# A change to a kernel

A Trainium2 kernel in raw Bass. Each change is traced through the code before it is run; then its result is given, and at the end why.

## The inputs

From the reference program:

~~~python
kernel_name = 'mk_gnn_resnorm_d2_gnn_r8_9f5202'
~~~

The reference program's inputs, by name, type and shape:

~~~text
x: float32 [6250, 128]
src: int32 [200000]
dst: int32 [200000]
edge_attr_128: float32 [200000, 128]
edge_weight: float32 [200000]
L0_gnn_W1: float32 [128, 128]
L0_gnn_b1: float32 [128]
L0_gnn_W2: float32 [128, 128]
L0_gnn_b2: float32 [128]
L0_gnn_W3: float32 [128, 128]
L0_gnn_b3: float32 [128]
L1_gnn_W1: float32 [128, 128]
L1_gnn_b1: float32 [128]
L1_gnn_W2: float32 [128, 128]
L1_gnn_b2: float32 [128]
L1_gnn_W3: float32 [128, 128]
L1_gnn_b3: float32 [128]
~~~

## The kernel

This version passes the check below. Parts that the changes do not touch are left out, as marked.

~~~python
import math
import numpy as np
import concourse.bass as bass
from concourse import mybir
from contextlib import ExitStack
F32 = mybir.dt.float32
BF16 = mybir.dt.bfloat16
F32R = mybir.dt.float32r
I32 = mybir.dt.int32
ALU = mybir.AluOpType
ACT = mybir.ActivationFunctionType
P = 128
N = 6250
E = 200000
D = 128
NT = -(-N // P)
# ... lines 17 to 20 left out
NB = -(-E // BLK)
EP = NB * BLK
CT = -(-(EP // P) // P)
GS = 10
IS = 7 * GS
IH = NT * IS
SB = 490
# ... lines 28 to 30 left out
ST = -(-S // P)
SP_ = ST * P
PARTS = 2
NG7 = 7
RING = 7
# ... lines 36 to 40 left out
PADNODE = 8191
SRCBITS = 13
CUTOFF = 5.0
# ... lines 44 to 48 left out
EPP = EP // P
KT = -(-EPP // P)
KR = EPP - (KT - 1) * P
KL = E - (P - 1) * EPP
# ... lines 53 to 60 left out
def gnn(nc, x, src, dst, edge_attr, edge_weight, w1, b1, w2, b2, w3, b3, v1, c1, v2, c2, v3, c3, out):
# ... lines 62 to 74 left out
    with outer:
        sb_in = lambda stack: (lambda name, shape, dt=F32: stack.enter_context(nc.sbuf_tensor(name, shape, dt)))
        sb = sb_in(outer)
        sem = lambda name: outer.enter_context(nc.semaphore(name))
        prep_sems = []
        def psem(name):
            prep_sems.append(nc.alloc_semaphore(name=name))
            return prep_sems[-1]
        ident = sb("ident", [P, P])
        iota_f = sb("iota_f", [P, P])
        pcol = sb("pcol", [P, 1])
        edge_src = sb("edge_src", [P, NB, C4], I32)
        edge_same = sb("edge_same", [P, NB, C4])
        edge_first = sb("edge_first", [P, NB, C4])
# ... lines 89 to 91 left out
        v1_sb, v2_sb = sb("v1_sb", [D, D]), sb("v2_sb", [D, D])
        c1_sb, c1_turned = sb("c1_sb", [D, 1]), sb("c1_turned", [D, 1])
        c1_over = sb("c1_over", [D, 1])
        c2_all = sb("c2_all", [P, BLK])
# ... lines 96 to 101 stand in the diff
        banks = [psum[:, 512 * i:512 * i + 512] for i in range(8)]
        x_sb = sb("x_sb", [P, NT, D])
# ... lines 104 to 108 left out
        AHEAD = RING - 2
        s_gin = [sem(f"s_granule_in{r}") for r in range(RING)]
# ... lines 111 to 133 stand in the diff
            rep_hi = sbt("rep_hi", [P, NT + 1], BF16)
            lo_t = sbt("lo_t", [P, SP_], BF16)
            hi_t = sbt("hi_t", [P, SP_, 2], BF16)
            RTILES = 9
            slots = gran[:].rearrange("p r i c -> p (r i c)")
            stage = slots[:, AHEAD * 7 * SB:RING * 7 * SB].rearrange("p (u t s) -> p u t s", u=2, t=NT)
# ... lines 140 to 153 left out
            chunk_no = sbt("chunk_no", [P, CT], I32)
# ... lines 155 to 162 left out
            kept = sbt("kept", [ST, P])
            row_sum = sbt("row_sum", [ST, P])
# ... lines 165 to 184 stand in the diff
            flat = lo_all
            first_hots = []
            for n, at in ((P, 0), (NT, P), (P, P + NT), (ST, 2 * P + NT)):
# ... lines 188 to 204 stand in the diff
            s_cnt, s_kt, s_kc, s_seg, s_tl, s_car, s_cc, s_ndr, s_nd, s_pair = (psem(n) for n in (
# ... lines 206 to 223 stand in the diff
                    whole = (EP // P) // P
                    rest = E // P - whole * P
                    with nc.allow_non_contiguous_dma(reason="first dst of every chunk and of every partition"):
                        sp.dma_start(fd_i[:, 0:whole], firsts[0:whole * P].rearrange("(t p) o -> p (t o)", p=P)
                                     ).then_inc(s_fd, 16)
# ... lines 229 to 258 stand in the diff
                                             stage[:, u % 2].rearrange("p (g h) s -> p g (h s)", g=NG7).unsqueeze(1)
                                             ).then_inc(s_pst[u % 2], 16)
                    sp.wait_ge(s_tf, len(fills))
                    for i in range(24, 28):
                        for u in range(4):
                            sp.wait_ge(s_ev, i * 28 + (4 + 7 * (u + 1)))
                            sp.dma_start(p_tiles[:, i * 4 + u:i * 4 + u + 1],
                                         stage[:, u % 2].rearrange("p (g h) s -> p g (h s)", g=NG7).unsqueeze(1)
                                         ).then_inc(s_pst[u % 2], 16)
# ... lines 268 to 272 left out
                    sp.wait_ge(s_pair, 1)
                    sp.dma_start(pair_d.rearrange("(r c) a -> r c a", c=P), pair[:]).then_inc(s_sml, 16)
# ... lines 275 to 293 stand in the diff
                            pool.indirect_dma_start(out=rows[:, j % 2, t - RB[j], :], out_offset=None, in_=pk_rows,
                                                    in_offset=bass.IndirectOffsetOnAxis(ap=chunk_i[:, t:t + 1], axis=0)
                                                    ).then_inc(s_row[j], 16)
                @block.vector
                def _(dve):
                    links = [0]
                    def link(ins):
                        links[0] += 1
                        ins.then_inc(s_link2, 1)
                        dve.wait_ge(s_link2, links[0])
                    nc.vector.memset(fd_i[:], PADNODE)
                    nc.vector.memset(e_dst[96:P, KL:EPP], PADNODE)
# ... lines 306 to 313 stand in the diff
                    nc.vector.memset(x_sb[:, NT - 1, :], 0.0).then_inc(s_xpad, 1)
                    dve.wait_ge(s_iota, 1)
                    nc.vector.tensor_copy(iota_f[:], iota_i)
                    link(nc.vector.tensor_copy(pcol[:], pcol_i[:]))
# ... lines 318 to 335 left out
                    dve.wait_ge(s_dst, 48)
                    link(nc.vector.tensor_scalar(e_pk, e_dst, SRCBITS, None, ALU.logical_shift_left))
                    dve.wait_ge(s_src, 48)
                    nc.vector.tensor_tensor(e_pk, e_pk, src_k, ALU.bitwise_or).then_inc(s_pk, 1)
                    dve.wait_ge(s_marks, 1)
                    nc.vector.tensor_copy(marks[:, 0:NT], banks[0][:, 0:NT])
                    nc.vector.tensor_copy(marks[:, NT:W2], banks[1][:, 0:ST]).then_inc(s_msb, 1)
                    dve.wait_ge(s_pre, 1)
                    nc.vector.tensor_tensor_scan(before[:, 0:NT], ones_f[:, 0:NT], banks[3][:, 0:NT], 0.0,
                                                 ALU.mult, ALU.add)
                    link(nc.vector.tensor_tensor_scan(before[:, NT:W2], ones_f[:, 0:ST], banks[3][:, NT:W2], 0.0,
                                                      ALU.mult, ALU.add))
                    link(nc.vector.tensor_tensor(upto[:], before[:], banks[2][:, 0:W2], ALU.add))
# ... lines 349 to 378 stand in the diff
                    nc.vector.tensor_scalar(strict[:], iota_f[0:ST, 0:ST], pcol[0:ST, 0:1], None, ALU.is_gt)
                    def hots(i, u):
                        r, at = u % 2, bass.ds(i * (4 * IS) + u * IS, IS)
                        lo_of = lo_t[:, at].rearrange("p (g s) -> p g s", g=7)
                        nc.vector.tensor_tensor(lo_hot[:, r], lo_of.unsqueeze(2).to_broadcast([P, 7, P, GS]),
                                                rep_lo[:].unsqueeze(1).to_broadcast([P, 7, P, GS]), ALU.is_equal)
                        pairs_of = (NT + 1) // 2
                        nc.vector.tensor_tensor(hi_hot[:, r].rearrange("p s (h a) -> p s h a", a=2),
                                                hi_t[:, at, :].unsqueeze(2).to_broadcast([P, IS, pairs_of, 2]),
                                                rep_hi[:].rearrange("p (h a) -> p h a", a=2).unsqueeze(1).to_broadcast(
                                                    [P, IS, pairs_of, 2]), ALU.is_equal).then_inc(s_hots, 1)
                    dve.sem_inc(s_fill, 14)
                    def read_rows(j):
                        a, b = RB[j], RB[j + 1]
                        n = b - a
                        dve.wait_ge(s_row[j], 16 * n)
                        if j:
                            dve.wait_ge(s_tf, fills_to[j - 1])
                            dve.wait_ge(s_lob, j)
                        row = rows[:, j % 2, 0:n, :]
                        link(nc.vector.tensor_scalar(edge_d[:, 0:n, :], row, SRCBITS, None,
                                                     ALU.arith_shift_right))
                        for t in range(a, b):
                            last = nc.vector.tensor_scalar(mine[:, t - a, :], edge_d[:, t - a, :], step_w[:, t:t + 1], 0.0,
                                                           ALU.is_equal, ALU.add, accum_out=cnt[:, t:t + 1])
                        link(last)
                        nc.vector.tensor_scalar(lo_i[:, 0:n, :], row, P - 1, None, ALU.bitwise_and
                                                ).then_inc(s_lo, 1)
                        link(nc.vector.tensor_scalar(hi_i[:, 0:n, :], row, 7, 63, ALU.arith_shift_right,
# ... lines 408 to 418 stand in the diff
                    def count_sums():
                        dve.wait_ge(s_kt, 1)
                        nc.vector.tensor_copy(kc[:], banks[4][0:ST, 0:2 * P].rearrange("r (a c) -> r a c", a=2)
# ... lines 422 to 427 left out
                    def carries():
                        dve.wait_ge(s_tl, 1)
                        nc.vector.tensor_copy(carry_c[:, 0:1], banks[6][0:ST, 0:1])
# ... lines 431 to 450 stand in the diff
                    nc.vector.tensor_scalar(pair[:, :, 0], row_sum[:], carry_c[:, 0:1], None, ALU.add)
                    nc.vector.scalar_tensor_tensor(pair[:, :, 1], kept[:], carry_c[:, 1:2], seg_sum[:], ALU.mult,
                                                   ALU.add).then_inc(s_pair, 1)
# ... lines 454 to 462 left out
                def _(act):
                    done = [0]
                    def tables(j):
                        n = RB[j + 1] - RB[j]
                        act.wait_ge(s_lo, j + 1)
                        if j:
                            act.wait_ge(s_tf, fills_to[j - 1])
                        nc.scalar.copy(lo_b[:, 0:n, :], lo_i[:, 0:n, :]).then_inc(s_lob, 1)
                        while done[0] < fills_to[j]:
                            f = done[0]
                            _, tab, a, b = fills[f]
                            act.wait_ge(s_tf, f + 1)
                            turned, n = banks[4 + f % TBANKS][:, 0:(b - a) * P], (b - a) * P
                            if tab == 0:
                                nc.scalar.copy(lo_t[:, a * P:b * P], turned).then_inc(s_te, 1)
                            else:
# ... lines 479 to 504 stand in the diff
                    act.wait_ge(s_recip, 1)
                    nc.scalar.activation(norm_src[:], norm_src[:], ACT.Sqrt)
                @block.tensor
                def _(pe):
# ... lines 509 to 516 left out
                    nc.tensor.matmul(banks[3][:, 0:W2], ones_f[:], marks[:], start=True, stop=True).then_inc(s_pre, 1)
                    pe.wait_ge(s_const, 1)
                    pe.wait_ge(s_wt, 48)
# ... lines 520 to 527 left out
                    def add_counts(r, g):
                        return nc.tensor.matmul(counts, ident_b[:], stage[:, r, :, g * GS:(g + 1) * GS],
                                                start=False, stop=False)
# ... lines 531 to 534 left out
                    def turn_tables(j):
                        pe.wait_ge(s_lob, j + 1)
                        pe.wait_ge(s_hib, j + 1)
                        while done[0] < fills_to[j]:
                            f = done[0]
                            _, tab, a, b = fills[f]
                            if f >= TBANKS:
                                pe.wait_ge(s_te, f - TBANKS + 1)
                            for t in range(a, b):
                                last = nc.tensor.matmul(banks[4 + f % TBANKS][:, (t - a) * P:(t - a + 1) * P],
                                                        (lo_b, hi_b)[tab][:, t - RB[j], :], ident_b[:],
                                                        start=True, stop=True)
                            last.then_inc(s_tf, 1)
                            done[0] += 1
                    def turn_counts():
                        pe.wait_ge(s_cnt, 1)
                        pe.wait_ge(s_te, len(fills))
                        nc.tensor.transpose(banks[4][0:ST, 0:P], marks[:, NT:W2], ident[:])
                        nc.tensor.transpose(banks[4][0:ST, P:2 * P], cnt[:], ident[:]).then_inc(s_kt, 1)
                    def ends_of_rows():
                        pe.wait_ge(s_seg, 1)
                        nc.tensor.matmul(banks[5][0:1, 0:ST], seg_sum[:, P - 1:P], ident[0:ST, 0:ST], start=True, stop=True)
                        nc.tensor.matmul(banks[5][0:1, ST:2 * ST], kept[:, P - 1:P], ident[0:ST, 0:ST], start=True, stop=True)
                        nc.tensor.matmul(banks[6][0:ST, 0:1], strict[:], row_sum[:, P - 1:P], start=True, stop=True
# ... lines 559 to 584 stand in the diff
                                     ).then_inc(s_cc, 1)
                    pe.wait_ge(s_ev, 4 + 7 * ITS)
                    for g in range(7):
                        add_counts(1, g)
                    nc.tensor.matmul(counts, zero_b[:], stage[:, 1, :, 0:GS], start=False, stop=True).then_inc(s_hist, 1)
        nc.clear_and_free_semaphores(prep_sems)
        nc.all_engine_barrier()
        with ExitStack() as ph:
# ... lines 593 to 598 left out
            x_again = sbt("x_again", [P, 2, 7, D])
# ... lines 600 to 607 left out
            b_all = [sbt(f"b_all{k}", [P, D]) for k in range(3)]
# ... lines 609 to 614 stand in the diff
            s_kn = [sem(f"s_kn_in{r}") for r in range(2)]
            s_gran, s_scan, s_scaled, s_z, s_zrow, s_ho = (sem(n) for n in (
                "s_granule_used", "s_block_scanned", "s_block_scaled", "s_times_w", "s_rows_biased", "s_h_copied"))
            s_hst = [sem(f"s_h_stored{r}") for r in range(2)]
            s_xg = [sem(f"s_x_gathered{q}") for q in range(NG7)]
            s_xl = sem("s_x_last_gathered")
            s_hm, s_p1, s_hp = (sem(n) for n in ("s_h_scaled", "s_part1", "s_part2"))
            s_pairs, s_link3, s_carry0 = sem("s_pairs_in"), sem("s_link3"), sem("s_carry_cleared")
            s_xr = [sem(f"s_x_again{r}") for r in range(2)]
            s_xz, s_ln, s_bn, s_rv, s_sd, s_x1, s_x1d = (sem(n) for n in (
# ... lines 625 to 641 left out
            class At:
# ... lines 643 to 652 left out
                def half(self):
# ... lines 654 to 666 left out
            with nc.Block() as block:
                @block.sync
                def _(sp):
                    col = lambda b: b.rearrange("(a b) -> a b", b=1)
                    def load_granule(i):
                        if i < 3 * BLOCKS * NG7:
# ... lines 673 to 675 left out
                                sp.wait_ge(s_wf, i - RING + 1)
# ... lines 677 to 682 stand in the diff
                            sp.dma_start(into, x[7 * q * P:(7 * q + 7) * P, :].rearrange("(t p) d -> p t d", p=P)
                                         ).then_inc(s_xr[q % 2], 16)
                        else:
# ... lines 686 to 688 left out
                            sp.dma_start(into[0:N - (NT - 1) * P, 6, :], x[(NT - 1) * P:N, :]).then_inc(s_xr[q % 2], 16)
# ... lines 690 to 692 left out
                    for r in range(2):
                        sp.wait_ge(s_pst[r], 16 * (ITS // 2 + 1))
# ... lines 695 to 706 left out
                    for n in range(3 * BLOCKS):
                        for g in range(NG7):
                            load_granule(NG7 * n + g + RING)
                            late_kn = n > BLOCKS and n % BLOCKS == 1
                            if g == (6 if late_kn else 3) and n + 1 < 3 * BLOCKS:
# ... lines 712 to 717 stand in the diff
                                        load_x_again(q)
                @block.gpsimd
                def _(pool):
                    pool.wait_ge(s_sml, 16 * 3)
                    for t in range(NT):
# ... lines 723 to 728 stand in the diff
                            stored = blocks_for(t)
# ... lines 730 to 737 left out
                def _(act):
                    def copy_h(k, m):
                        r = m.parity()
                        act.wait_ge(s_zrow, m.value(1, 1))
                        act.wait_ge(s_hst[r], m.half().value(32, 32))
                        nc.scalar.activation(h_out[:, r].rearrange("p t d -> p (t d)"), rbanks[r][:],
                                             ACT.Relu if k < 2 else ACT.Identity).then_inc(s_ho, 1)
# ... lines 745 to 870 left out
                def _(dve):
                    links = [0]
                    def link(ins):
                        links[0] += 1
                        ins.then_inc(s_link3, 1)
                        dve.wait_ge(s_link3, links[0])
# ... lines 877 to 895 left out
                    def scale_h(k, q):
# ... lines 897 to 899 left out
                        nc.vector.tensor_tensor(part, part, norm_src[:, 7 * q:7 * q + 7].unsqueeze(2).to_broadcast([P, 7, D]),
                                                ALU.mult).then_inc(s_hm, 1)
# ... lines 902 to 907 left out
                    def rest_h(k, q):
                        dve.wait_ge(s_p1, NG7 * k + q + 1)
                        nc.vector.tensor_tensor(hps[:, 7 * q:7 * q + 7, 1, :], x_sb[:, 7 * q:7 * q + 7, :],
                                                hps_f[:, 7 * q:7 * q + 7, 0, :], ALU.subtract).then_inc(s_hp, 1)
                    def last_rows():
                        dve.wait_ge(s_pairs, 16 * NT)
                        link(nc.vector.tensor_scalar(has_f[:], pairs[:, :, 1], 0.0, None, ALU.is_gt))
# ... lines 915 to 920 stand in the diff
                    dve.sem_inc(s_scan, 2)
# ... lines 922 to 925 left out
                    def layer_norm(i):
# ... lines 927 to 930 left out
                        nc.vector.tensor_tensor(x_sb[:, a:b, :], x_sb[:, a:b, :], x_again[:, q % 2, a - 7 * q:b - 7 * q],
                                                ALU.add).then_inc(s_ln, 1)
# ... lines 933 to 959 left out
                    for n in range(3 * BLOCKS):
# ... lines 961 to 969 left out
                        for g in range(NG7):
# ... lines 971 to 991 left out
                            elif k < 2 and b == BLOCKS - 1 and 1 <= g <= 5:
                                rest_h(k + 1, g - 1)
                            elif k == 2 and b in PARTS_AT and g == 2:
# ... lines 995 to 1000 stand in the diff
                            if n == 3 * BLOCKS - 2:
# ... lines 1002 to 1019 left out
        with ExitStack() as ph:
# ... lines 1021 to 1042 left out
            s_v, s_fac, s_row, s_run, s_link4 = (sem(n) for n in (
# ... lines 1044 to 1060 left out
            with nc.Block() as block:
# ... lines 1062 to 1117 left out
                def _(act):
# ... lines 1119 to 1148 left out
                    def rest2(f):
                        if 0 <= f < PAIRS:
# ... lines 1151 to 1154 left out
                            nc.scalar.activation(a2[:, f % V, 0:n], ps2[f % 2][:, 0:n], ACT.Relu, bias=soft_max[:],
                                                 scale=-1.0).then_inc(s_r2, 1)
# ... lines 1157 to 1224 left out
                def _(dve):
                    links = [0]
                    def link(ins):
                        links[0] += 1
                        ins.then_inc(s_link4, 1)
                        dve.wait_ge(s_link4, links[0])
# ... lines 1231 to 1459 left out
~~~

## The check

Each version is built for the chip and then run in the instruction-level simulator with its race detector on. The run must end, and the outputs must be finite and agree with the reference within bounds. A version can fail by a data race, a semaphore race, a deadlock, NaN or inf, wrong values, a read of memory that it has not written, or a refusal by the build. The simulator fills memory that was never written with NaN and refuses most reads of bytes that still belong to an earlier tile.

## Change 1, to the kernel above

~~~diff
--- before.py
+++ after.py
@@ -96,6 +96,7 @@
         fd_i = sb("fd_i", [P, CT], I32)
         part_same, part_new, part_one = sb("part_same", [P, 1]), sb("part_new", [P, 1]), sb("part_one", [P, 1])
         e_row = sb("e_row", [P, 1], I32)
+        e_next = sb("e_next", [P, 1], I32)
         s_fd = psem("s_first_in")
         center, halves, soft_max = sb("center", [P, 1]), sb("halves", [P, 1]), sb("soft_max", [P, 1])
         psum = outer.enter_context(nc.psum_tensor("psum", [P, 8 * 512], F32))
@@ -111,23 +112,24 @@
         s_pst = [sem(f"s_counts_stored{r}") for r in range(2)]
         s_sml = sem("s_small_stored")
         p_rows = p_d.rearrange("g p (b i) c -> g p b i c", i=7)
+        src_k = edge_src[:].rearrange("p b c -> p (b c)")
+        same_k = edge_same[:].rearrange("p b c -> p (b c)")
+        first_k = edge_first[:].rearrange("p b c -> p (b c)")
+        def load_edges(sp, tile, flat, signal):
+            sp.dma_start(tile[0:112], flat[0:112 * EPP].rearrange("(p k) -> p k", k=EPP)).then_inc(signal, 16)
+            sp.dma_start(tile[112:P - 1], flat[112 * EPP:(P - 1) * EPP].rearrange("(p k) -> p k", k=EPP)
+                         ).then_inc(signal, 16)
+            sp.dma_start(tile[P - 1:P, 0:KL], flat[(P - 1) * EPP:E].rearrange("(a k) -> a k", a=1)
+                         ).then_inc(signal, 16)
         with ExitStack() as ph:
             sbt = sb_in(ph)
             pcol_i = sbt("pcol_i", [P, 1], I32)
             ones_row = sbt("ones_row", [1, D])
-            e_next = sbt("e_next", [P, 1], I32)
-            e_same = sbt("e_same", [P, EPP])
-            half_pi = sbt("half_pi", [P, 1])
-            first_new = sbt("first_new", [P, 1])
-            all_same, goes_on = sbt("all_same", [P, 1]), sbt("goes_on", [P, 1])
-            at_row = sbt("at_row", [P, 1])
+            half_pi, cutoff, half = (sbt(n, [P, 1]) for n in ("minus_half_pi", "cutoff", "half"))
             s_pads, s_iota, s_const = psem("s_pads"), psem("s_iota"), psem("s_const")
             s_dst, s_src, s_next, s_wt = psem("s_dst_in"), psem("s_src_in"), psem("s_next_in"), psem("s_wt_in")
             s_pk, s_prep, s_wtt, s_wtc = psem("s_packed"), psem("s_prep_stored"), psem("s_wt_turned"), psem("s_wt_copied")
-            s_ang, s_sin = psem("s_ang"), psem("s_sin")
-            src_k = edge_src[:].rearrange("p b c -> p (b c)")
-            same_k = edge_same[:].rearrange("p b c -> p (b c)")
-            first_k = edge_first[:].rearrange("p b c -> p (b c)")
+            s_short, s_sin, s_halves = psem("s_short_of_cutoff"), psem("s_sin"), psem("s_halves")
             lo_hot = sbt("lo_hot", [P, 2, 7, P, GS], BF16)
             hi_hot = sbt("hi_hot", [P, 2, IS, NT + 1], BF16)
             rep_lo = sbt("rep_lo", [P, P, GS], BF16)
@@ -165,20 +167,21 @@
             tails = sbt("tails", [1, 2, ST])
             carry_r = sbt("carry_r", [1, ST + 1])
             carry_c = sbt("carry_c", [ST, 2])
-            RB = [-(-j * 16 * IS // P) for j in range(8)]
-            assert RB[7] <= ST
-            RB[7] = ST
+            SPLIT = (0, 1, 4, 8, 12, 16, 20, 24, 28)
+            GROUPS = len(SPLIT) - 1
+            LASTG = GROUPS - 1
+            RB = [-(-c * 4 * IS // P) for c in SPLIT]
+            assert RB[GROUPS] <= ST and max(b - a for a, b in zip(RB, RB[1:])) <= RTILES
+            RB[GROUPS] = ST
             lo_all = lo_hot[:].rearrange("p r g i s -> p (r g i s)")
             hi_all = hi_hot[:].rearrange("p r s h -> p (r s h)")
             FIRSTS = CT * (2 * P + NT + ST) + 1
             lent = lambda tile, start, n, dt: tile[:, start + 2 * EPP * n:start + 2 * EPP * (n + 1)].bitcast(dt)
-            assert FIRSTS % 2 == 0 and FIRSTS + 8 * EPP <= 14 * P * GS
-            e_in, number_k, e_ang = (lent(lo_all, FIRSTS, n, F32) for n in range(3))
-            iota_k = lent(lo_all, FIRSTS, 3, I32)
+            assert FIRSTS <= 14 * P * GS
             e_dst, e_pk = (lent(hi_all, 0, n, I32) for n in range(2))
-            assert RB[1] * P + 2 * EPP + 2 * KT * P <= SP_
-            e_wt = lent(lo_t, RB[1] * P, 0, F32)
-            wt_t = lo_t[:, RB[1] * P + 2 * EPP:RB[1] * P + 2 * EPP + 2 * KT * P].bitcast(F32).rearrange(
+            assert RB[2] * P + 2 * EPP + 2 * KT * P <= SP_
+            e_wt = lent(lo_t, RB[2] * P, 0, F32)
+            wt_t = lo_t[:, RB[2] * P + 2 * EPP:RB[2] * P + 2 * EPP + 2 * KT * P].bitcast(F32).rearrange(
                 "p (j k) -> p j k", k=P)
             iota_i = hi_all[:, 4 * EPP:4 * EPP + 2 * P].bitcast(I32)
             number_i = hi_all[:, 4 * EPP + 2 * P:4 * EPP + 2 * (P + ST)].bitcast(I32)
@@ -188,17 +191,17 @@
                 first_hots.append(flat[:, CT * at:CT * (at + n)].rearrange("p (c n) -> p c n", n=n))
             TBANKS = 3
             fills = []
-            for j in range(7):
+            for j in range(GROUPS):
                 for tab in range(2):
                     for a in range(RB[j], RB[j + 1], 4):
                         fills.append((j, tab, a, min(a + 4, RB[j + 1])))
-            fills_to = [sum(1 for f in fills if f[0] <= j) for j in range(7)]
+            fills_to = [sum(1 for f in fills if f[0] <= j) for j in range(GROUPS)]
             s_num, s_oh, s_marks, s_msb, s_pre = (psem(n) for n in (
                 "s_numbers", "s_first_hots", "s_marks", "s_marks_copied", "s_prefix"))
             s_chunk, s_link2, s_hots, s_sum, s_zero = (psem(n) for n in (
                 "s_chunk", "s_link2", "s_hots_ready", "s_counts_summed", "s_zeros"))
             s_hist, s_recip, s_xpad, s_xin = (psem(n) for n in ("s_hist", "s_recip", "s_x_padded", "s_x_in"))
-            s_row = [psem(f"s_rows_in{j}") for j in range(7)]
+            s_row = [psem(f"s_rows_in{j}") for j in range(GROUPS)]
             s_lo, s_lob, s_hib, s_tf, s_te = (psem(n) for n in (
                 "s_lo_ready", "s_lo_cast", "s_hi_cast", "s_table_filled", "s_table_copied"))
             s_fill, s_ev = psem("s_counts_filled"), psem("s_counts_copied")
@@ -206,18 +209,12 @@
                 "s_cnt", "s_kc_turned", "s_kc_copied", "s_segments", "s_tails", "s_carry", "s_carry_col",
                 "s_norm_recip", "s_norm", "s_pairs"))
             s_pks = psem("s_packed_stored")
-            parts_of = lambda j: ((4 * j, 4 * j + 1), (4 * j + 1, 4 * j + 4)) if j < 6 else (
-                (4 * j, 4 * j + 1), (4 * j + 1, 4 * j + 3), (4 * j + 3, 4 * j + 4))
+            parts_of = lambda j: ((SPLIT[j], SPLIT[j] + 1), (SPLIT[j] + 1, SPLIT[j + 1])) if j < LASTG else (
+                (SPLIT[j], SPLIT[j] + 1), (SPLIT[j] + 1, SPLIT[j] + 3), (SPLIT[j] + 3, SPLIT[j + 1]))
             counts = banks[7][:, 0:GS * NT]
             with nc.Block() as block:
                 @block.sync
                 def _(sp):
-                    def load(tile, flat, signal):
-                        sp.dma_start(tile[0:112], flat[0:112 * EPP].rearrange("(p k) -> p k", k=EPP)).then_inc(signal, 16)
-                        sp.dma_start(tile[112:P - 1], flat[112 * EPP:(P - 1) * EPP].rearrange("(p k) -> p k", k=EPP)
-                                     ).then_inc(signal, 16)
-                        sp.dma_start(tile[P - 1:P, 0:KL], flat[(P - 1) * EPP:E].rearrange("(a k) -> a k", a=1)
-                                     ).then_inc(signal, 16)
                     sp.wait_ge(s_pads, 1)
                     firsts = dst[0:(E // P) * P].rearrange("(c e) -> c e", e=P)[:, 0:1]
                     starts = dst[EPP:(P - 1) * EPP].rearrange("(p k) -> p k", k=EPP)[:, 0:1]
@@ -229,30 +226,33 @@
                         sp.dma_start(fd_i[0:rest, whole:CT], firsts[whole * P:E // P]).then_inc(s_fd, 16)
                         sp.dma_start(fd_i[rest:rest + 1, whole:CT], dst[(E // P) * P:(E // P) * P + 1].rearrange(
                             "(a b) -> a b", a=1)).then_inc(s_fd, 16)
-                    load(e_dst, dst, s_dst)
-                    load(src_k, src, s_src)
+                    load_edges(sp, e_dst, dst, s_dst)
+                    load_edges(sp, src_k, src, s_src)
                     with nc.allow_non_contiguous_dma(reason="first dst of every partition"):
                         sp.dma_start(e_next[0:112], starts[0:112]).then_inc(s_next, 16)
                         sp.dma_start(e_next[112:P - 2], starts[112:P - 2]).then_inc(s_next, 16)
                         sp.dma_start(e_next[P - 2:P - 1], dst[(P - 1) * EPP:(P - 1) * EPP + 1].rearrange(
                             "(a b) -> a b", a=1)).then_inc(s_next, 16)
-                    load(e_wt, edge_weight, s_wt)
+                    load_edges(sp, e_wt, edge_weight, s_wt)
                     sp.wait_ge(s_pk, 1)
                     sp.dma_start(pk_d.rearrange("(p k) -> p k", k=EPP), e_pk).then_inc(s_pks, 16)
                     sp.wait_ge(s_iota, 1)
                     sp.dma_start(run_d[ONES_ROW:ONES_ROW + 1, :], ones_row[:]).then_inc(s_prep, 16)
-                    sp.wait_ge(s_xpad, 1)
-                    sp.dma_start(x_sb[:, 0:NT - 1, :], x[0:(NT - 1) * P, :].rearrange("(t p) d -> p t d", p=P)
-                                 ).then_inc(s_xin, 16)
-                    sp.dma_start(x_sb[0:N - (NT - 1) * P, NT - 1, :], x[(NT - 1) * P:N, :]).then_inc(s_xin, 16)
                     sp.wait_ge(s_wtc, -(-KT // 4))
                     sp.dma_start(wt_d[0:(KT - 1) * P * P].rearrange("(j k p) -> k j p", k=P, p=P), wt_t[:, 0:KT - 1, :]
                                  ).then_inc(s_prep, 16)
                     sp.dma_start(wt_d[(KT - 1) * P * P:EP].rearrange("(k p) -> k p", p=P), wt_t[0:KR, KT - 1, :]
                                  ).then_inc(s_prep, 16)
                     p_tiles = p_d.rearrange("g p i c -> p i g c")
-                    for j in range(6):
-                        with sp.Fori(4 * j, 4 * j + 4) as i:
+                    sp.wait_ge(s_xpad, 1)
+                    for j in range(LASTG):
+                        if 2 <= j < 6:
+                            a, b = (j - 2) * 12, (j - 1) * 12
+                            sp.dma_start(x_sb[:, a:b, :], x[a * P:b * P, :].rearrange("(t p) d -> p t d", p=P)
+                                         ).then_inc(s_xin, 16)
+                        if j == 6:
+                            sp.dma_start(x_sb[0:N - (NT - 1) * P, NT - 1, :], x[(NT - 1) * P:N, :]).then_inc(s_xin, 16)
+                        with sp.Fori(SPLIT[j], SPLIT[j + 1]) as i:
                             for u in range(4):
                                 sp.wait_ge(s_ev, i * 28 + (4 + 7 * (u + 1)))
                                 sp.dma_start(p_tiles[:, bass.ds(i * 4 + u, 1)],
@@ -275,19 +275,18 @@
                     sp.wait_ge(s_nd, 1)
                     sp.dma_start(kn_d[1].rearrange("(r c) -> r c", c=P), norm_s[:]).then_inc(s_sml, 16)
                     sp.wait_ge(s_prep, 16 * 3)
-                    sp.wait_ge(s_xin, 32)
+                    sp.wait_ge(s_xin, 16 * 5)
                 @block.gpsimd
                 def _(pool):
                     nc.gpsimd.memset(ones_row[:], 1.0)
                     nc.gpsimd.iota(iota_i, [[1, P]], base=0, channel_multiplier=0)
                     nc.gpsimd.iota(pcol_i[:], [[1, 1]], base=0, channel_multiplier=1)
-                    nc.gpsimd.iota(chunk_no[:], [[P, CT]], base=0, channel_multiplier=1)
+                    nc.gpsimd.iota(chunk_no[:], [[P, CT]], base=0, channel_multiplier=1).then_inc(s_iota, 1)
                     nc.gpsimd.iota(number_i, [[P, ST]], base=0, channel_multiplier=1).then_inc(s_num, 1)
-                    nc.gpsimd.iota(iota_k, [[1, EPP]], base=0, channel_multiplier=0).then_inc(s_iota, 1)
                     pk_rows = pk_d.rearrange("(c e) -> c e", e=P)
                     pool.wait_ge(s_chunk, 1)
                     pool.wait_ge(s_pks, 16)
-                    for j in range(7):
+                    for j in range(GROUPS):
                         if j >= 2:
                             pool.wait_ge(s_hib, j - 1)
                         for t in range(RB[j], RB[j + 1]):
@@ -306,8 +305,9 @@
                     nc.vector.memset(src_k[96:P, KL:EPP], PADNODE)
                     nc.vector.memset(e_wt[96:P, KL:EPP], 0.0)
                     nc.vector.memset(e_next[:], -2).then_inc(s_pads, 1)
-                    nc.vector.memset(half_pi[:], math.pi / 2)
-                    nc.vector.memset(e_same[:, 0:1], 0.0)
+                    nc.vector.memset(half_pi[:], -math.pi / 2)
+                    nc.vector.memset(cutoff[:], CUTOFF)
+                    nc.vector.memset(half[:], 0.5).then_inc(s_halves, 1)
                     nc.vector.memset(ones_f[:], 1.0)
                     nc.vector.memset(zeros_r[:], 0.0)
                     nc.vector.memset(zero_b[:], 0.0)
@@ -349,30 +349,6 @@
                     nc.vector.tensor_copy(chunk_i[:], upto[:, NT:W2]).then_inc(s_chunk, 1)
                     nc.vector.tensor_tensor(step_w[:], number[:], upto[:, NT:W2], ALU.subtract)
                     nc.vector.tensor_tensor(last_i[:], number[:, 0:NT], upto[:, 0:NT], ALU.add)
-                    dve.wait_ge(s_wt, 48)
-                    nc.vector.tensor_scalar(e_ang, e_wt, CUTOFF, None, ALU.min).then_inc(s_ang, 1)
-                    nc.vector.tensor_scalar(e_in, e_wt, CUTOFF, None, ALU.is_lt)
-                    nc.vector.tensor_copy(number_k, iota_k)
-                    link(nc.vector.tensor_tensor(e_same[:, 1:EPP], e_dst[:, 1:EPP], e_dst[:, 0:EPP - 1], ALU.is_equal))
-                    for g in range(-(-KT // 4)):
-                        a, b = 4 * g, min(4 * g + 4, KT)
-                        dve.wait_ge(s_wtt, g + 1)
-                        n = P if b < KT else KR
-                        nc.vector.tensor_copy(wt_t[0:n, a:b, :], banks[4 + g % 3][0:n, 0:(b - a) * P].rearrange(
-                            "k (j p) -> k j p", p=P)).then_inc(s_wtc, 1)
-                    dve.wait_ge(s_pk, 1)
-                    nc.vector.tensor_scalar(src_k, src_k, float(N - 1), None, ALU.min)
-                    link(nc.vector.scalar_tensor_tensor(number_k[:, 1:EPP], e_same[:, 1:EPP], float(2 * 2048),
-                                                        number_k[:, 1:EPP], ALU.mult, ALU.add))
-                    link(nc.vector.tensor_reduce(first_new[:], number_k[:, 1:EPP], mybir.AxisListType.X, ALU.min))
-                    nc.vector.tensor_scalar(all_same[:], first_new[:], float(2 * 2048), None, ALU.is_ge)
-                    link(nc.vector.tensor_scalar(at_row[:], first_new[:], float(EPP), -1.0, ALU.min, ALU.add))
-                    nc.vector.scalar_tensor_tensor(e_row[:], pcol[:], float(EPP), at_row[:], ALU.mult, ALU.add)
-                    dve.wait_ge(s_next, 48)
-                    link(nc.vector.tensor_tensor(goes_on[:], e_next[:], e_dst[:, EPP - 1:EPP], ALU.is_equal))
-                    link(nc.vector.tensor_tensor(part_same[:], all_same[:], goes_on[:], ALU.mult))
-                    nc.vector.tensor_tensor(part_new[:], goes_on[:], part_same[:], ALU.subtract)
-                    nc.vector.tensor_scalar(part_one[:], goes_on[:], -1.0, 1.0, ALU.mult, ALU.add)
                     nc.vector.memset(stage[:, 1], 0.0).then_inc(s_zero, 1)
                     nc.vector.tensor_copy(rep_lo[:], iota_f[:].unsqueeze(2).to_broadcast([P, P, GS]))
                     nc.vector.tensor_scalar(rep_hi[:], iota_f[:, 0:NT + 1], 1.0, None, ALU.add)
@@ -408,11 +384,6 @@
                                                      ALU.bitwise_and))
                         nc.vector.scalar_tensor_tensor(hi_b[:, 0:n, :], hi_i[:, 0:n, :], 1.0, mine[:, 0:n, :],
                                                        ALU.add, ALU.mult).then_inc(s_hib, 1)
-                    dve.wait_ge(s_sin, 1)
-                    link(nc.vector.tensor_scalar(e_ang, e_ang, 0.5, 0.5, ALU.mult, ALU.add))
-                    link(nc.vector.tensor_tensor(e_ang, e_ang, e_in, ALU.mult))
-                    link(nc.vector.tensor_tensor(same_k, e_same[:], e_ang, ALU.mult))
-                    link(nc.vector.tensor_tensor(first_k, e_ang, same_k, ALU.subtract))
                     read_rows(0)
                     dve.wait_ge(s_pks, 16)
                     dve.wait_ge(s_prep, 16 * 3)
@@ -431,20 +402,26 @@
                         link(nc.vector.tensor_copy(tails[:], banks[5][0:1, 0:2 * ST].rearrange("o (a r) -> o a r", a=2)))
                         nc.vector.tensor_tensor_scan(carry_r[0:1, 1:ST + 1], tails[0:1, 1, :], tails[0:1, 0, :], 0.0,
                                                      ALU.mult, ALU.add).then_inc(s_car, 1)
-                    for j in range(7):
+                    dve.wait_ge(s_te, fills_to[0])
+                    for u in range(4):
+                        dve.wait_ge(s_fill, 7 * (u + 1))
+                        hots(0, u)
+                        if u == 1:
+                            read_rows(1)
+                    for j in range(1, GROUPS):
                         dve.wait_ge(s_te, fills_to[j])
                         for a, b in parts_of(j):
                             with dve.Fori(a, b) as i:
                                 for u in range(4):
                                     dve.wait_ge(s_fill, i * 28 + 7 * (u + 1))
                                     hots(i, u)
-                            if j < 6 and a == 4 * j:
+                            if j < LASTG and a == SPLIT[j]:
                                 read_rows(j + 1)
-                            if j == 5 and a == 4 * j:
+                            if j == LASTG - 1 and a == SPLIT[j]:
                                 nc.vector.memset(carry_r[0:1, 0:1], 0.0).then_inc(s_cnt, 1)
-                            if j == 5 and b == 4 * j + 4:
+                            if j == LASTG - 1 and b == SPLIT[j + 1]:
                                 count_sums()
-                            if j == 6 and b == 4 * j + 3:
+                            if j == LASTG and b == SPLIT[j] + 3:
                                 carries()
                     dve.wait_ge(s_cc, 1)
                     link(nc.vector.tensor_copy(carry_c[:, 1:2], banks[6][0:ST, 8:9]))
@@ -479,26 +456,43 @@
                                 nc.scalar.copy(hi_t[:, a * P:b * P, :], turned.unsqueeze(2).to_broadcast([P, n, 2])
                                                ).then_inc(s_te, 1)
                             done[0] += 1
-                    act.wait_ge(s_ang, 1)
-                    nc.scalar.activation(e_ang, e_ang, ACT.Sin, bias=half_pi[:], scale=-math.pi / CUTOFF
+                    act.wait_ge(s_halves, 1)
+                    for g in range(-(-KT // 4)):
+                        a, b = 4 * g, min(4 * g + 4, KT)
+                        act.wait_ge(s_wtt, g + 1)
+                        n = P if b < KT else KR
+                        nc.scalar.copy(wt_t[0:n, a:b, :], banks[4 + g % 3][0:n, 0:(b - a) * P].rearrange(
+                            "k (j p) -> k j p", p=P)).then_inc(s_wtc, 1)
+                    act.wait_ge(s_wt, 48)
+                    nc.scalar.activation(first_k, e_wt, ACT.Relu, bias=cutoff[:], scale=-1.0).then_inc(s_short, 1)
+                    act.wait_ge(s_short, 1)
+                    nc.scalar.activation(first_k, first_k, ACT.Sin, bias=half_pi[:], scale=math.pi / CUTOFF
                                          ).then_inc(s_sin, 1)
+                    act.wait_ge(s_sin, 1)
+                    nc.scalar.activation(first_k, first_k, ACT.Identity, bias=half[:], scale=0.5)
                     act.sem_inc(s_ev, 4)
                     for r in range(2):
                         act.sem_inc(s_pst[r], 16)
                     tables(0)
-                    for j in range(7):
+                    def copy_counts(i, u):
+                        act.wait_ge(s_pst[u % 2], i * 32 + 16 * (u // 2 + 1))
+                        for g in range(7):
+                            f = u * 7 + g
+                            act.wait_ge(s_fill, i * 28 + (f + 15))
+                            act.wait_ge(s_sum, i * 28 + (f + 1))
+                            nc.scalar.copy(stage[:, u % 2, :, g * GS:(g + 1) * GS],
+                                           banks[f % 4][:, 0:GS * NT].rearrange("p (s h) -> p h s", h=NT)
+                                           ).then_inc(s_ev, 1)
+                    for u in range(4):
+                        copy_counts(0, u)
+                        if u == 1:
+                            tables(1)
+                    for j in range(1, GROUPS):
                         for a, b in parts_of(j):
                             with act.Fori(a, b) as i:
                                 for u in range(4):
-                                    act.wait_ge(s_pst[u % 2], i * 32 + 16 * (u // 2 + 1))
-                                    for g in range(7):
-                                        f = u * 7 + g
-                                        act.wait_ge(s_fill, i * 28 + (f + 15))
-                                        act.wait_ge(s_sum, i * 28 + (f + 1))
-                                        nc.scalar.copy(stage[:, u % 2, :, g * GS:(g + 1) * GS],
-                                                       banks[f % 4][:, 0:GS * NT].rearrange("p (s h) -> p h s", h=NT)
-                                                       ).then_inc(s_ev, 1)
-                            if j < 6 and a == 4 * j:
+                                    copy_counts(i, u)
+                            if j < LASTG and a == SPLIT[j]:
                                 tables(j + 1)
                     act.wait_ge(s_ndr, 1)
                     nc.scalar.activation(norm_s[:], norm_s[:], ACT.Sqrt).then_inc(s_nd, 1)
@@ -559,26 +553,30 @@
                                          ).then_inc(s_tl, 1)
                     pe.wait_ge(s_wtc, -(-KT // 4))
                     turn_tables(0)
-                    for j in range(7):
+                    def count_steps(i, u):
+                        pe.wait_ge(s_hots, i * 4 + (u + 1))
+                        for g in range(7):
+                            f = u * 7 + g
+                            pe.wait_ge(s_ev, i * 28 + (f + 1))
+                            for s in range(GS):
+                                last = nc.tensor.matmul(banks[f % 4][:, s * NT:(s + 1) * NT], lo_hot[:, u % 2, g, :, s],
+                                                        hi_hot[:, u % 2, g * GS + s, 0:NT], start=True, stop=True)
+                            last.then_inc(s_fill, 1)
+                            add_counts((u + 1) % 2, g).then_inc(s_sum, 1)
+                    for u in range(4):
+                        count_steps(0, u)
+                        if u == 1:
+                            turn_tables(1)
+                    for j in range(1, GROUPS):
                         for a, b in parts_of(j):
                             with pe.Fori(a, b) as i:
                                 for u in range(4):
-                                    pe.wait_ge(s_hots, i * 4 + (u + 1))
-                                    for g in range(7):
-                                        f = u * 7 + g
-                                        pe.wait_ge(s_ev, i * 28 + (f + 1))
-                                        for s in range(GS):
-                                            last = nc.tensor.matmul(banks[f % 4][:, s * NT:(s + 1) * NT],
-                                                                    lo_hot[:, u % 2, g, :, s],
-                                                                    hi_hot[:, u % 2, g * GS + s, 0:NT],
-                                                                    start=True, stop=True)
-                                        last.then_inc(s_fill, 1)
-                                        add_counts((u + 1) % 2, g).then_inc(s_sum, 1)
-                            if j < 6 and a == 4 * j:
+                                    count_steps(i, u)
+                            if j < LASTG and a == SPLIT[j]:
                                 turn_tables(j + 1)
-                            if j == 5 and a == 4 * j:
+                            if j == LASTG - 1 and a == SPLIT[j]:
                                 turn_counts()
-                            if j == 6 and a == 4 * j:
+                            if j == LASTG and a == SPLIT[j]:
                                 ends_of_rows()
                     pe.wait_ge(s_car, 1)
                     nc.tensor.matmul(banks[6][0:ST, 8:9], carry_r[0:1, 0:ST], ones_f[0:1, 0:1], start=True, stop=True
@@ -609,6 +607,12 @@
             mom = sbt("mom", [P, NT, 2])
             stat = sbt("stat", [P, NG7, 6])
             rstd = sbt("rstd", [P, NT])
+            edge_part = x_again[:].rearrange("p r t d -> p (r t d)")[:, 0:EPP]
+            edge_ints = edge_part.bitcast(I32)
+            first_new, at_row = sbt("first_new", [P, 1]), sbt("at_row", [P, 1])
+            all_same, goes_on = sbt("all_same", [P, 1]), sbt("goes_on", [P, 1])
+            s_epad, s_edge, s_esame, s_eno = (sem(n) for n in (
+                "s_edge_padded", "s_edge_in", "s_edges_compared", "s_edge_numbers"))
             ybanks, rbanks = banks[0:2], banks[2:4]
             s_v, s_w, s_cst = sem("s_filter_weights_in"), sem("s_layer_weights_in"), sem("s_constants")
             s_wn, s_wf, s_un = sem("s_near_widened"), sem("s_far_widened"), sem("s_near_used")
@@ -677,6 +681,8 @@
                             sp.dma_start(gran[:, i % RING], p_rows[g, :, b]).then_inc(s_gin[i % RING], 16)
                     def load_x_again(q):
                         into = x_again[:, q % 2]
+                        if q == 0:
+                            sp.wait_ge(s_esame, 8)
                         if q >= 2:
                             sp.wait_ge(s_ln, q - 1)
                         if q < NG7 - 1:
@@ -712,6 +718,12 @@
                                 if n:
                                     sp.wait_ge(s_scaled, n)
                                 load_kn(At(n + 1), At((n + 1) % BLOCKS))
+                            if n == 4 and g == 5:
+                                sp.wait_ge(s_epad, 1)
+                                load_edges(sp, edge_ints, dst, s_edge)
+                            if n == 6 and g == 4:
+                                sp.wait_ge(s_epad, 2)
+                                load_edges(sp, edge_part, edge_weight, s_edge)
                             if n >= 2 * BLOCKS and g == 5:
                                 for b, q in X_AT.items():
                                     if n == 2 * BLOCKS + b:
@@ -723,6 +735,8 @@
                         pool.indirect_dma_start(out=pairs[:, t, :], out_offset=None, in_=pair_d,
                                                 in_offset=bass.IndirectOffsetOnAxis(ap=last_i[:, t:t + 1], axis=0)
                                                 ).then_inc(s_pairs, 16)
+                    pool.wait_ge(s_esame, 2)
+                    nc.gpsimd.iota(edge_ints, [[1, EPP]], base=0, channel_multiplier=0).then_inc(s_eno, 1)
                     for k in range(1, 4):
                         pool.wait_ge(s_hp, NG7 * k)
                         for t in range(NT):
@@ -915,6 +929,48 @@
                         nc.vector.tensor_scalar(alt_f[:], has_f[:], float(-ONES_ROW), float(ONES_ROW), ALU.mult, ALU.add)
                         link(nc.vector.scalar_tensor_tensor(has_f[:], pairs[:, :, 0], -1.0, has_f[:], ALU.add, ALU.mult))
                         nc.vector.tensor_tensor(last_row[:], has_f[:], alt_f[:], ALU.add)
+                    def edge_work(n, g):
+                        if (n, g) == (4, 4):
+                            nc.vector.memset(edge_ints[96:P, KL:EPP], PADNODE).then_inc(s_epad, 1)
+                        elif (n, g) == (5, 2):
+                            dve.wait_ge(s_edge, 48)
+                            nc.vector.memset(same_k[:, 0:1], 0.0)
+                            nc.vector.tensor_tensor(same_k[:, 1:EPP], edge_ints[:, 1:EPP], edge_ints[:, 0:EPP - 1],
+                                                    ALU.is_equal).then_inc(s_esame, 1)
+                            nc.vector.tensor_tensor(goes_on[:], e_next[:], edge_ints[:, EPP - 1:EPP], ALU.is_equal
+                                                    ).then_inc(s_esame, 1)
+                        elif (n, g) == (5, 4):
+                            dve.wait_ge(s_eno, 1)
+                            nc.vector.tensor_copy(edge_part, edge_ints).then_inc(s_esame, 1)
+                        elif (n, g) == (5, 5):
+                            dve.wait_ge(s_esame, 3)
+                            nc.vector.scalar_tensor_tensor(edge_part[:, 1:EPP], same_k[:, 1:EPP], float(2 * 2048),
+                                                           edge_part[:, 1:EPP], ALU.mult, ALU.add).then_inc(s_esame, 1)
+                        elif (n, g) == (5, 6):
+                            dve.wait_ge(s_esame, 4)
+                            nc.vector.tensor_reduce(first_new[:], edge_part[:, 1:EPP], mybir.AxisListType.X, ALU.min
+                                                    ).then_inc(s_esame, 1)
+                        elif (n, g) == (6, 2):
+                            dve.wait_ge(s_esame, 5)
+                            nc.vector.memset(edge_part[96:P, KL:EPP], 0.0).then_inc(s_epad, 1)
+                            nc.vector.tensor_scalar(all_same[:], first_new[:], float(2 * 2048), None, ALU.is_ge)
+                            link(nc.vector.tensor_scalar(at_row[:], first_new[:], float(EPP), -1.0, ALU.min, ALU.add))
+                            nc.vector.scalar_tensor_tensor(e_row[:], pcol[:], float(EPP), at_row[:], ALU.mult, ALU.add)
+                            link(nc.vector.tensor_tensor(part_same[:], all_same[:], goes_on[:], ALU.mult))
+                            nc.vector.tensor_tensor(part_new[:], goes_on[:], part_same[:], ALU.subtract)
+                            nc.vector.tensor_scalar(part_one[:], goes_on[:], -1.0, 1.0, ALU.mult, ALU.add)
+                        elif (n, g) == (6, 3):
+                            nc.vector.tensor_scalar(src_k, src_k, float(N - 1), None, ALU.min)
+                        elif (n, g) == (9, 3):
+                            dve.wait_ge(s_edge, 96)
+                            nc.vector.scalar_tensor_tensor(first_k, edge_part, CUTOFF, first_k, ALU.is_lt, ALU.mult
+                                                           ).then_inc(s_esame, 1)
+                        elif (n, g) == (9, 4):
+                            dve.wait_ge(s_esame, 6)
+                            nc.vector.tensor_tensor(same_k, same_k, first_k, ALU.mult).then_inc(s_esame, 1)
+                        elif (n, g) == (9, 5):
+                            dve.wait_ge(s_esame, 7)
+                            nc.vector.tensor_tensor(first_k, first_k, same_k, ALU.subtract).then_inc(s_esame, 1)
                     nc.vector.memset(halves[:], 0.5)
                     nc.vector.memset(soft_max[:], SOFT_MAX)
                     nc.vector.tensor_scalar(center[:], pcol[:], -DELTA, None, ALU.mult).then_inc(s_cst, 1)
@@ -995,6 +1051,7 @@
                                 layer_norm(PARTS_AT[b])
                             if n == 4 and g == 3:
                                 last_rows()
+                            edge_work(n, g)
                             if n == 2 * BLOCKS + 14 and g == 4:
                                 dve.wait_ge(s_ln, 5)
                                 nc.vector.memset(x_again[:, 0, 6, :], 0.0).then_inc(s_xz, 1)
~~~

### Trace

1. The diff, in order.
   - `e_next` moves to the outer stack. `load_edges` and the `src_k`/`same_k`/`first_k` views move out of the phase. `e_same`, `first_new` and similar tiles leave phase 1, and `cutoff`, `half`, `s_short`, `s_halves` arrive.
   - Seven row groups become eight through `SPLIT`. `RB`, `fills`, `s_row` and `parts_of` follow, and `e_wt`/`wt_t` now start at `RB[2]*P` of `lo_t`.
   - The sync queue loads x in five pieces during the counting. `s_iota` moves to the `chunk_no` iota.
   - DVE loses the whole edge block, with its waits on `s_wt`, `s_wtt`, `s_pk`, `s_next` and `s_sin`.
   - ACT takes the weight copies and Relu/Sin/Identity into `first_k`. Trip 0 of the counting is unrolled on DVE, ACT and PE.
   - Phase 2 gains `edge_part`/`edge_ints` over `x_again`, the semaphores `s_epad`, `s_edge`, `s_esame`, `s_eno`, and `edge_work`.

2. Groups. `4*IS` is 280, so `RB` is 0, 3, 9, 18, 27, 35, 44, 53, then `ST`. Computed, 28*280/128 = 61.25 gives 62. The widest group is 9 = `RTILES`. Chunk 0 reads table columns 0 to 279, and group 0 fills 3*128 = 384. Chunks 1 to 3 end at 1120, and group 1 fills up to 1152. `parts_of(7)` gives 24–25, 25–27, 27–28, which matches the static `range(24, 28)` stores. The counts agree.

3. Does unrolled trip 0 stall? DVE starts `s_fill` at 14, so `hots(0,0)` and `hots(0,1)` pass at 7 and 14, then `read_rows(1)` runs. PE does `count_steps(0,0)`, `(0,1)`, then `turn_tables(1)`, which needs `s_lob`, `s_hib` of 2. ACT's `copy_counts(0,1)` needs at most `s_fill` 13+15 = 28 = 14+14, which PE's two steps supply. ACT then runs `tables(1)` on `s_lo` 2 from `read_rows(1)`. DVE's `hots(0,2)` needs 21, supplied by PE's first step. `s_pst` thresholds are 16, 16, 32, 32 against the seed of 16 and the stores. No cycle.

4. Borrowed bytes. ACT reads `e_wt` after `act.wait_ge(s_wt, 48)`, ahead of `tables(0)`. Fills from group 2 on reach `RB[2]*P` and would overwrite `e_wt` and `wt_t`. DVE passes `dve.wait_ge(s_prep, 16 * 3)` after `read_rows(0)`, before any later `s_lo`, so the `wt_d` stores have landed. PE's transposes of `e_wt` end before `pe.wait_ge(s_wtc, ...)`. `e_dst`/`e_pk` in `hi_hot` are guarded by `dve.wait_ge(s_pks, 16)` before `hots`. Closed.

5. The cosine. Relu(5 − w) lies in [0, 5] for w not negative. Times π/5 minus π/2 it lies in [−π/2, π/2], and its sine is cos(πw/5). Identity with 0.5 and 0.5 follows. `s_halves` covers the three constants, and `s_short`, `s_sin` link the in-place activations. The cutoff factor is applied in phase 2 by `is_lt` and `mult`. Values agree.

6. Removed waits, one by one.
   - `s_wt`: now taken by ACT, and PE keeps its own.
   - `s_wtt`: taken by ACT.
   - `s_pk`: sync waits for it, and DVE touches `src_k` again only in phase 2.
   - `s_sin`: ACT waits.
   - `dve.wait_ge(s_next, 48)`: is it taken over anywhere? The added lines of phase 1 hold no wait on `s_next`, and in phase 2 `edge_work(5,2)` waits only `s_edge`.

7. Follow `s_next`. The sync engine still issues three loads into `e_next`, each `.then_inc(s_next, 16)`. The queue's last waits are `s_prep` and `s_xin`, and neither counts those loads. Could a later DMA on the same queue order them? The Trainium skill's DMA page says that completion is not FIFO per issuing engine and that the completion semaphore is the ordering a kernel has. `s_wt` reaching 48, or `s_xin` reaching 80, is therefore not `s_next` reaching 48.

8. What meets the unordered loads? `s_next` comes from `psem`, so it is in `prep_sems`. After the block stands `nc.clear_and_free_semaphores(prep_sems)`. The three +16 increments come from DMA engines, and no engine has observed them, so an engine barrier does not cover them. The clear is not ordered after the increments. In the version before, DVE's wait at 48 stood between them.

9. The data side. In phase 2, `nc.vector.tensor_tensor(goes_on[:], e_next[:], edge_ints[:, EPP - 1:EPP], ALU.is_equal` reads `e_next`, now in the outer stack. Its writers are the DVE memset and those same loads, and no printed wait on `s_next` orders the loads with this read. That could be a data race on the same missing wait, met later than the clear. Omitted lines could hold another wait on `s_next`, but no printed line shows one.

10. The rest of `edge_work`. `s_esame` runs 2 at (5,2), 3 at (5,4), 4, 5, then 6, 7, 8 at block 9, and `load_x_again(0)` waits for 8. The pool iota overwrites `edge_ints` after `s_esame` 2, and DVE waits `s_eno`. `s_edge` goes past 48 only after `s_epad` 2, which follows DVE's wait for 48, and then 96 is awaited. Sync at (4,5) waits for the memset DVE does at (4,4), so no circle appears. These hold.

11. x loads: four pieces of 12 tiles and one tail make 16*5, the awaited total. The memset of tile 48 is ahead through `s_xpad`.

12. Weighing. The schedule, bytes and arithmetic hold. The dropped `s_next` wait leaves three DMA increments that nothing orders with the clear at the phase's end. The clear comes first in program order on every schedule, so the forecast is a semaphore race. A data race on `e_next` is the second possibility, if the clear goes unremarked.

Verdict before the run: it fails with a semaphore race (chance of passing: 12 in 100).

### Result

The version failed with a semaphore race.

~~~text
SemaphoreRace: Pool (I-10095) clears semaphore 116:s_next_in from 48 to 0 but is not ordered after these increments of it, which may then land after it:
  SP (I-63) (incremented it to 32)
  SP (I-64) (incremented it to 48)
~~~

## Trying a fix

Steps 6 to 8 found this: `s_next_in` is `s_next`, and SP I-63 and I-64 are two of its three loads' increments. A repair needs one wait for 48 before the clear; on SP, the barrier also orders the later `goes_on` read of `e_next`.

~~~diff
--- before.py
+++ after.py
@@ -277,4 +277,5 @@
                     sp.wait_ge(s_prep, 16 * 3)
                     sp.wait_ge(s_xin, 16 * 5)
+                    sp.wait_ge(s_next, 48)
                 @block.gpsimd
                 def _(pool):
~~~

The three loads raise `s_next` to exactly 48, so the new wait ends and orders all of them before the clear and, through the barrier, before phase 2 reads `e_next`. The loads depend only on earlier SP waits, so no cycle is added. The remaining risk is a second fault in `edge_work` or in the reuse of `x_again`, which the first run never reached; the printed counts there hold. Chance of passing: 83 in 100.

The patched version passed the check.

The pass confirms that the one added wait closes the reported race, and that `edge_work` and the reuse of `x_again` hide no second fault that the check finds; the patched version was not run on a chip. It cures the fault and keeps the whole change. A wait on DVE before its phase 1 work ends would also do, since the barrier and the clear come later.

## Why change 1 failed

An increment issued ahead of a clear is safe from it only when something orders it before the clear, and for a DMA the sure way is a wait for its full count on some engine that reaches the barrier. Before the change, `dve.wait_ge(s_next, 48)` in the deleted edge block gave that order, and it also guarded `goes_on`. The semaphore did stand at 48 in the simulated run, so what was missing is the order.

On a chip too, the Trainium skill's page "DMA: Bandwidth & Descriptors" gives the completion semaphore as the ordering available. Harm needs these early loads to be still in flight at the end of a long phase, which is unlikely and not run.

The trace in hindsight. Step 6 decided it, by listing the waits of the removed block and finding no successor for the one on `s_next`; steps 7 and 8 carried it to the clear. The message names two of the three increments, so the three unordered increments of steps 8 and 12 go beyond what it reports; why the one to 16 is not listed is not shown. A race on the read of `e_next` in step 9 is not reported by the failing run, and in the patched version the same wait orders it. Step 9's doubt about a hidden wait is settled: none ordered the clear after the two named increments. Steps 4 and 10 lean partly on left-out lines of the tensor engine and of the phase 2 loop.

To carry over. When a consumer moves to a later phase, check that each wait in the removed block still stands somewhere before the phase's semaphores are cleared; DMA increments that nobody waits for can be left unordered with the clear, and the barrier alone did not order the two named here, from SP's loads.
